# A change to a kernel

A Trainium2 kernel in Tile. Each change is traced through the code before it is run; then its result is given, and at the end why.

## The inputs

From the reference program:

~~~python
kernel_name = 'mk_decoder_preln_d1_seqx_r4_4b78f9'
~~~

The reference program's inputs, by name, type and shape:

~~~text
x: float32 [4, 512, 512]
ctx_1024: float32 [4, 512, 256]
L0_attn_w_qkv: float32 [1536, 512]
L0_attn_w_out: float32 [512, 512]
L0_attn_b_out: float32 [512]
L0_xattn_Wq: float32 [128, 256]
L0_xattn_bq: float32 [128]
L0_xattn_Wk: float32 [128, 256]
L0_xattn_bk: float32 [128]
L0_ffn_Wg: float32 [8, 512, 512]
L0_ffn_Wu: float32 [8, 512, 512]
L0_ffn_Wd: float32 [8, 512, 512]
L0_ffn_Ga: float32 [2, 512, 64]
L0_ffn_Gb: float32 [2, 64, 512]
L0_ffn_Ua: float32 [2, 512, 64]
L0_ffn_Ub: float32 [2, 64, 512]
L0_ffn_Da: float32 [2, 512, 64]
L0_ffn_Db: float32 [2, 64, 512]
L0_ffn_Wr: float32 [512, 8]
L0_ffn_temperature: float32 [1]
~~~

## The kernel

This version passes the check below. Parts that the changes do not touch are left out, as marked.

~~~python
import math
from contextlib import ExitStack
import concourse.bass as bass
import concourse.tile as tile
from concourse import mybir
from concourse.bass import ds, ts
from concourse.masks import make_identity
from concourse._compat import with_exitstack
F32 = mybir.dt.float32
F32R = mybir.dt.float32r
F16 = mybir.dt.float16
BF16 = mybir.dt.bfloat16
# ... lines 13 to 17 left out
PSUM = bass.MemoryType.PSUM
DRAM = bass.MemoryType.DRAM
XN_ACT = True
MAX_DEBT = 2000.0
LEAD = 14
X_FIRST = True
LOAD = 6
PITCH = (1900.0, 1900.0, 1900.0, 1700.0)
# ... lines 26 to 35 stand in the diff
ORDER = [2, 3, 4, 0, 1, 5, 6, 7]
PAIRS_AT = {0: 4, 2: 0, 4: 6}
PLAN_AT = 3
LOAD_AT = 8
WORK_AT = 12
GATHERS = 3
P = 128
TILES = 16
FIRST = 3
SECOND = 2
JOBS = 1
VT = 2 * TILES
TABLE = {
    "upto": P,
    "upto_tile": P,
    "before_tile": P,
# ... lines 52 to 63 left out
def tile_decoder_layer(
    ctx: ExitStack,
# ... lines 66 to 75 left out
    Wg: bass.AP,
    Wu: bass.AP,
    Wd: bass.AP,
    GaT: bass.AP,
    Gb: bass.AP,
    UaT: bass.AP,
    Ub: bass.AP,
    DaT: bass.AP,
    Db: bass.AP,
# ... lines 85 to 88 left out
):
    nc = tc.nc
    B, S, D = x.shape
    C = ctxT.shape[1]
    E = Wg.shape[0]
    NL, R, _ = GaT.shape
    NT = S // P
    ND = D // P
    NC = C // P
    NB = S // P
    HD = 32
    H = D // HD
# ... lines 101 to 103 left out
    const = ctx.enter_context(tc.tile_pool(name="const", bufs=1))
    dram = ctx.enter_context(tc.tile_pool(name="dram", bufs=1, space=DRAM))
    xin = x.rearrange("b (i p) d -> b p i d", p=P)
    xout = out.rearrange("b (i p) d -> b p i d", p=P)
    rows_d = dram.tile([B * S, D + E], F32, name="rows_d")
    aT_d = [dram.tile([P, 2, NT, S], F32R, name=f"aT_d{b}") for b in range(B)]
    w_d = [dram.tile([P, 2, D], F32R, name=f"w_d{n}") for n in range(4 * ND)]
    def dma(dst, src):
        dst, src = (t.bitcast(F32) if t.dtype == F32R else t for t in (dst, src))
        return nc.sync.dma_start(dst, src)
    def split_hi(dst, src):
        nc.scalar.copy(dst, src)
    def split_lo(dst, src, hi):
        nc.vector.tensor_tensor(dst, src, hi.bitcast(F32), ALU.subtract)
    clock = [0.0]
    def spend(moving):
        n = math.prod(moving.shape[1:])
        least = 25.0 if mybir.dt.size(moving.dtype) == 2 else 107.0
        passes = 2 if moving.dtype == F32 else 1
        clock[0] += passes * max(least, n / 2.4)
    def matmul(pm, stationary, moving, start, stop):
        nc.tensor.matmul(pm, stationary, moving, start=start, stop=stop)
        spend(moving)
# ... lines 127 to 134 stand in the diff
            mh, ml = mov(c)
            matmul(pm, sh, mh, start=(c == chunks[0]), stop=False)
            matmul(pm, sh, ml, start=False, stop=False)
            matmul(pm, sl, mh, start=False, stop=(c == chunks[-1]))
            if c != chunks[-1]:
                yield MID
    def run(steps):
        for _ in steps:
            pass
# ... lines 144 to 149 left out
    before = const.tile([P, E, E], F32, name="before")
# ... lines 151 to 155 left out
    bo_sb = const.tile([P, D], F32, name="bo_sb")
    wr_raw = const.tile([P, ND, E], F32, name="wr_raw")
    itemp = const.tile([P, 1], F32, name="itemp")
    def constants():
        dma(bq_sb, bq)
        dma(bk_sb, bk)
        dma(bo_sb, b_out.to_broadcast([P, D]))
        dma(wr_raw, Wr.rearrange("(c p) e -> p c e", p=P))
        dma(itemp, temperature.to_broadcast([P, 1]))
        nc.vector.reciprocal(itemp, itemp)
    chosen = const.tile([P, E, B * NT], BF16, name="chosen")
# ... lines 167 to 169 left out
    tails = ctx.enter_context(ExitStack())
    xrp = tails.enter_context(tc.tile_pool(name="xrp", bufs=1, side="right"))
    half = tails.enter_context(tc.tile_pool(name="half", bufs=2, side="right"))
    tiles = tails.enter_context(tc.tile_pool(name="tiles", bufs=4, side="right"))
    wo = tails.enter_context(tc.tile_pool(name="wo", bufs=4, side="right"))
    work = tails.enter_context(tc.tile_pool(name="work", bufs=3, side="right"))
    stat = tails.enter_context(tc.tile_pool(name="stat", bufs=4, side="right"))
    rt = tails.enter_context(tc.tile_pool(name="rt", bufs=1, side="right"))
    ps_m = tails.enter_context(tc.tile_pool(name="ps_m", bufs=2, space=PSUM, side="right"))
    def pm_tile(name):
        return ps_m.tile([P, 512], F32, tag="pm", name=f"pm_{name}")
    def pair(name, pool):
        return tuple(pool.tile([P, 4, 512], F32R, tag="half", name=f"{name}_{w}") for w in "hl")
    def raw_tile(name):
        return work.tile([P, 512], F32, tag="raw", name=name)
    pm = pm_tile("warm")
    for _ in range(WARM):
        nc.tensor.matmul(pm, warm[:, 0:P], warm, start=True, stop=True)
    xr = {}
    def normed(rows, name):
# ... lines 190 to 192 left out
        st = new([6], "bn")
        mv = new([2], "mv")
        for k, (src, _) in enumerate(rows):
            nc.vector.bn_stats(st[:, k], src)
            nc.vector.bn_aggr(mv[:, k], st[:, k])
# ... lines 198 to 205 left out
        for k, (src, dst) in enumerate(rows):
            scale, bias = t[:, k : k + 1], nm[:, k : k + 1]
            if k % 4 < 2:
                nc.scalar.activation(dst, src, AF.Identity, bias=bias, scale=scale)
            else:
                nc.vector.tensor_scalar(dst, src, scale, bias, ALU.mult, ALU.add)
    def transposed(src, hi, lo, name, chunks=range(ND), psum=pm_tile):
        n = len(chunks)
        pt = psum(f"t{name}")[:, 0 : n * P].rearrange("p (c k) -> p c k", c=n)
        for k, c in enumerate(chunks):
            transpose(pt[:, k, :], src[:, ts(c, P)], ident)
        split_hi(hi, pt)
        split_lo(lo, pt, hi)
    def transposed_tile(src, name):
        t = tiles.tile([P, 2, ND, P], F32R, tag="tile", name=name)
        transposed(src, t[:, 0], t[:, 1], name)
        return t
    def idle(count):
        for _ in range(count):
            yield None
    def router(b, logits):
# ... lines 227 to 231 left out
        nc.vector.tensor_scalar(inh, logits, itemp, -80.0, ALU.mult, ALU.max)
# ... lines 233 to 239 left out
        nc.vector.tensor_scalar(dist, inh, GOLDEN_CENTER, None, ALU.subtract)
# ... lines 241 to 266 left out
        nc.vector.tensor_tensor(
            chosen[:, :, ds(b * NT, NT)],
# ... lines 269 to 284 left out
        dma(rows_d[ds(b * S, S), D : D + E].rearrange("(i p) e -> p i e", p=P), wz)
    current_tails = set()
    projected = set()
    def tail(b):
        shared = {"routed": 0}
        current_tails.update(range(NT))
        split = (range(ND),) if b < B - 1 else (range(ND - 1), range(ND - 1, ND))
        def load():
            shared["logits"] = rt.tile([P, NT, E], F32, tag="logits", name=f"logits_{b}")
            xr[b] = xrp.tile([P, NT, D], F32, tag="xr", name=f"xr{b}")
            tc.keep_in_program_order(dma(xr[b], xin[b]))
            for i in range(NT):
                nc.gpsimd.tensor_tensor(xr[b][:, i, :], xr[b][:, i, :], bo_sb, ALU.add)
            w = [wo.tile([P, 2, D], F32R, tag="wo", name=f"wo{c}_{b}") for c in range(ND)]
            for c in range(ND):
                dma(w[c], w_d[3 * ND + c])
            shared["w"] = w
            aT = pair(f"aTr_{b}", half)
            for k in range(2):
                dma(aT[k], aT_d[b][:, k])
            shared["aT"] = aT
            for i in range(NT):
                shared["o", i] = tiles.tile([P, 2, ND, P], F32R, tag="tile", name=f"oT_{b}_{i}")
        def turn(i, chunks):
            o, t = os_[b][:, i, :, :].rearrange("p h d -> p (h d)"), shared["o", i]
            hi, lo = (t[:, k, ds(chunks[0], len(chunks)), :] for k in range(2))
            transposed(o, hi, lo, f"o_{b}_{i}_{chunks[0]}", chunks)
# ... lines 312 to 316 left out
        def project(i, chunks):
            w, t = shared["w"], shared["o", i]
# ... lines 319 to 321 left out
        def most():
# ... lines 323 to 330 left out
            shared["most"] = True
        def begin():
# ... lines 333 to 335 left out
            for i in range(NT):
                turn(i, split[-1])
                shared[i] = True
                yield
        def chain(i):
            while i not in shared:
                yield clock[0] + 300.0
            aT = shared["aT"]
            row = xr[b][:, i, :]
            def norm(name):
                xn = raw_tile(f"xn{name}")
                normed([(row, xn)], name)
# ... lines 348 to 356 stand in the diff
            yield from pause(EVICTED)
            yield from product(
# ... lines 359 to 367 stand in the diff
                transpose(pt[:, ts(c, P)], xn[:, ts(c, P)], ident)
            xt = work.tile([P, D], F32, tag="xt", name=f"xtf_{b}_{i}", bufs=2)
            nc.scalar.copy(xt, pt)
            yield
            yield from pause(EVICTED)
            pm = pm_tile(f"lg_{b}_{i}")
            for c in range(ND):
                matmul(
                    pm[:, 0:E],
                    xt[:, ts(c, P)],
                    wr_raw[:, c, :],
                    start=(c == 0),
                    stop=(c == ND - 1),
                )
# ... lines 382 to 388 stand in the diff
        return rest if len(split) == 1 else (most(), rest)
    flat = out.rearrange("b s d -> (b s) d")
    ident_of = const.tile([P, E, FIRST + SECOND], I32, name="ident_of")
    held = const.tile([P, E], F32, name="held")
    def slot_tables(pool, name):
        whole = pool.tile([P, sum(TABLE.values())], F32, name=f"tables{name}")
        dma(whole, tables_in)
        tb, at = {}, 0
# ... lines 397 to 401 left out
        for n, k in enumerate(list(TABLE)[0:4]):
            tb[k] = counting[:, ts(n, P)]
        return tb
    class Slots:
        def __init__(self, pool, psum, tb, name):
            self.pool, self.psum, self.tb, self.name = pool, psum, tb, name
        def new(self, shape, dtype, tag, bufs=1):
            self.number = getattr(self, "number", 0) + 1
            return self.pool.tile(
                [P, *shape], dtype, tag=tag, name=f"{tag}{self.name}_{self.number}", bufs=bufs
            )
        def counts(self):
            new, tb = self.new, self.tb
            pm = self.psum(f"counts{self.name}")
            matmul(
                pm[:, 0:P],
                chosen.rearrange("p e a -> p (e a)"),
                tb["upto"],
                start=True,
                stop=True,
            )
            total = new([P], BF16, "total")
            nc.vector.tensor_copy(total, pm[:, P - 1 : P].to_broadcast([P, P]))
            local = new([P], F32, "local")
            nc.scalar.copy(local, pm[:, 0:P])
            yield
            yield from pause(EVICTED)
            pm = self.psum(f"bases{self.name}")
            matmul(pm[:, 0:P], total, tb["upto_tile"], start=True, stop=True)
            matmul(
                pm[:, P : P + 1], tb["before_tile"], total[:, 0:1], start=True, stop=True
            )
            matmul(pm[:, P + 1 : P + 2], tb["same"], total[:, 0:1], start=True, stop=True)
            ends = self.ends = new([E, VT + 1], F32, "ends")
            nc.gpsimd.memset(ends[:, :, 0:1], -1.0)
            first, others = ends[:, :, 1 : TILES + 1], ends[:, :, TILES + 1 : VT + 1]
            nc.vector.tensor_copy(first, pm[:, 0:P].rearrange("p (e a) -> p e a", e=E))
            base = new([2], F32, "base")
            nc.scalar.copy(base, pm[:, P : P + 2])
            nc.vector.tensor_tensor(
                others, tb["end"].rearrange("p (e a) -> p e a", e=E), first, ALU.subtract
            )
            nc.vector.tensor_tensor(
                others,
                others,
                ends[:, :, TILES : TILES + 1].to_broadcast([P, E, TILES]),
                ALU.add,
            )
            self.count = ends[:, :, TILES]
            upto = [new([P], F32, f"upto{w}") for w in range(2)]
            nc.vector.tensor_scalar(upto[0], local, base[:, 0:1], None, ALU.add)
            nc.vector.scalar_tensor_tensor(
                upto[1], tb["number"], base[:, 1:2], upto[0], ALU.add, ALU.subtract
            )
            self.upto = upto
            yield
        def part(self, k0, n, first=None):
            new = self.new
            slot = self.slot = new([n, E], F32, "slot")
            col = self.tb["slot"][:, ds(k0, n)].unsqueeze(2).to_broadcast([P, n, E])
            if first is None:
# ... lines 463 to 475 left out
            for w in range(2):
                at = w * TILES
                nc.vector.tensor_tensor(
# ... lines 479 to 481 left out
                    ALU.subtract,
# ... lines 483 to 485 left out
            for k in range(n):
                pm = self.psum(f"hot{self.name}_{k0}_{k}").bitcast(F32R)
                for w in range(2):
                    transpose(
                        pm[:, ts(w, P)], hot[:, k, w].rearrange("p e a -> p (e a)"), identr
                    )
                t = new([2 * P], F32R, "hotT", bufs=n)
                nc.scalar.copy(t, pm[:, 0 : 2 * P].bitcast(F32))
                self.hots.append(t)
# ... lines 495 to 497 left out
            second = new([n, E], F32, "second")
            nc.vector.tensor_scalar(
                second, tile_of, float(TILES), -float(TILES * P), ALU.is_ge, ALU.mult
            )
            nc.vector.scalar_tensor_tensor(
                tile_of, tile_of, float(P), second, ALU.mult, ALU.add
            )
        def experts(self, e, at):
            new, slot = self.new, self.slot
            n = len(self.hots)
            own = [new([2, P], F32R, f"own{w}", bufs=2) for w in range(2)]
            for w in range(2):
                nc.vector.tensor_tensor(
                    own[w],
                    self.upto[w].unsqueeze(1).to_broadcast([P, 2, P]),
                    self.tb["expert"][:, ds(e, 2)].unsqueeze(2).to_broadcast([P, 2, P]),
                    ALU.mult,
                )
            yield from pause(EVICTED)
            before = new([n, 2], F32, "before", bufs=2)
            for k in range(0, n, 2):
                m = min(2, n - k)
                pm = self.psum(f"upto{self.name}_{e}_{at}_{k}")
                pm = pm.rearrange("p (k e t) -> p k e t", k=2, e=2)
                for q in range(m):
                    for w in range(2):
                        matmul(
                            pm[:, q].rearrange("p e t -> p (e t)"),
                            self.hots[k + q][:, ts(w, P)],
                            own[w].rearrange("p e t -> p (e t)"),
                            start=(w == 0),
                            stop=(w == 1),
                        )
                le = new([2, 2, P], BF16, "le", bufs=2)
                nc.vector.tensor_tensor(
                    le[:, 0:m],
                    pm[:, 0:m],
                    slot[:, ds(k, m), ds(e, 2)].unsqueeze(3).to_broadcast([P, m, 2, P]),
                    ALU.is_le,
                )
                nc.vector.tensor_reduce(before[:, ds(k, m), :], le[:, 0:m], AX.X, ALU.add)
                yield
            nc.vector.tensor_tensor(before, before, self.tile_of[:, :, ds(e, 2)], ALU.add)
            nc.vector.tensor_copy(
                ident_of[:, ds(e, 2), ds(at, n)], before.rearrange("p k e -> p e k")
            )
    def first_lists(pool):
        s = Slots(pool, pm_tile, slot_tables(pool, "1"), "1")
        yield from s.counts()
        yield from s.part(0, FIRST)
        nc.vector.tensor_scalar(held, s.count, float(FIRST * P), None, ALU.min)
        for e in range(0, E, 2):
            yield from s.experts(e, 0)
    order = ORDER
    pools, taken, mids = {}, {}, {}
    merged = [dram.tile([NL * D, D], F32, name=f"merged{k}") for k in range(3)]
    parts = (range(FIRST), range(FIRST, FIRST + SECOND))
    def turned_tile(name):
        return ps_x.tile([P, 512], F32, tag="pt", name=name)
    def gather(idx, name, pool, rows=B * S):
        g = pool.tile([P, D + E], F32R, tag="g", name=f"g{name}", bufs=GATHERS)
# ... lines 559 to 562 left out
            bass.IndirectOffsetOnAxis(ap=idx.bitcast(U32), axis=0),
        )
        return g
    def scatter(idx, y):
        nc.gpsimd.indirect_dma_start(
            flat[:, :],
            bass.IndirectOffsetOnAxis(ap=idx.bitcast(U32), axis=0),
            y[:, :],
            None,
            compute_op=ALU.add,
        )
    def raw_weights(e, pool, low_pool, psum):
        raws = []
        for k, w in enumerate((Wg, Wu, Wd)):
            raw = pool.tile([P, ND, D], F32, tag="wraw", name=f"wraw{e}_{k}")
            dma(raw, w[e].rearrange("(c p) f -> p c f", p=P))
            if e < NL:
                a, bb = ((GaT, Gb), (UaT, Ub), (DaT, Db))[k]
                low = lambda t, dt: low_pool.tile([P, 2, D], dt, tag=t, name=f"{t}{e}_{k}", bufs=1)
                both = low("lraw", F32)
                for n in range(2):
                    dma(both[ds(n * R, R), 0, :], a[e])
                    dma(both[ds(n * R, R), 1, :], bb[e])
                hi, lo = low("lhi", F32R), low("llo", F32R)
                split_hi(hi, both)
                split_lo(lo, both, hi)
                st = low_pool.tile([P, D], F32R, tag="lst", name=f"lst{e}_{k}", bufs=1)
                nc.vector.tensor_copy(st[0:R, :], hi[0:R, 0, :].bitcast(F32))
                nc.vector.tensor_copy(st[R:P, :], lo[R:P, 0, :].bitcast(F32))
                for c in range(ND):
                    pl = psum(f"lr_{e}_{k}_{c}")
                    matmul(pl, st[:, ts(c, P)], hi[:, 1, :], start=True, stop=False)
                    matmul(
                        pl, hi[0:R, 0, ts(c, P)], lo[0:R, 1, :], start=False, stop=True
                    )
                    nc.vector.tensor_tensor(raw[:, c, :], raw[:, c, :], pl, ALU.add)
# ... lines 599 to 607 stand in the diff
            if k < 2:
                src = raws[k][:, :, ts(f, P)]
                hi3, lo3 = (t.rearrange("p (c f) -> p c f", c=ND) for t in (hi, lo))
            else:
                src, hi3, lo3 = raws[k][:, f, :], hi, lo
            split_hi(hi3, src)
            split_lo(lo3, src, hi3)
            pieces[k, f] = (hi3, lo3)
        return pieces
    def rows_in(e, h):
        n = len(parts[h])
        xt = [
            pools[h].tile([P, ND, n * P], F32R, tag=f"xt{w}", name=f"xt{w}_{e}_{h}", bufs=1)
            for w in "hl"
        ]
        scales = []
        for i, k in enumerate(parts[h]):
            g = gather(ident_of[:, e, k : k + 1], f"_{e}_{k}", pools[h], (B - 1 + h) * S)
            pt = turned_tile(f"xt_{e}_{k}")
            for c in range(ND):
                transpose(pt.bitcast(F32R)[:, ts(c, P)], g[:, ts(c, P)], identr)
            pt3 = pt.rearrange("p (c k) -> p c k", c=ND)
            hi, lo = (t[:, :, ts(i, P)] for t in xt)
            split_hi(hi, pt3)
            split_lo(lo, pt3, hi)
            wcol = pools[0].tile([P, 1], F32, tag="wcol", name=f"wcol_{e}_{k}", bufs=12)
            nc.gpsimd.tensor_copy(wcol, g.bitcast(F32)[:, D + e : D + e + 1])
            scales.append(wcol)
            yield
        taken[e, h] = xt, scales
    def up(e, h, w):
        n = len(parts[h]) * P
        xt = taken[e, h][0]
        mid = mids[e, h] = []
        for f in range(ND):
            pg = ps_g.tile([P, S], F32, tag="pg", name=f"pg_{e}_{h}_{f}")[:, 0:n]
            pu = ps_g.tile([P, S], F32, tag="pu", name=f"pu_{e}_{h}_{f}")[:, 0:n]
            for k, p in ((0, pg), (1, pu)):
                hi, lo = w[k, f]
                yield from mm3(
                    p,
                    lambda c: (hi[:, c, :], lo[:, c, :]),
                    lambda c: (xt[0][:, c, :], xt[1][:, c, :]),
                    range(ND),
                )
                yield
            sg = pools[0].tile([P, n], F32, tag="sg", name=f"sg_{e}_{h}_{f}", bufs=3)
            nc.scalar.activation(sg, pg, AF.Silu)
            nc.vector.tensor_tensor(sg, sg, pu, ALU.mult)
            hi, lo = (
                pools[h].tile([P, n], F32R, tag="mid", name=f"mid{w_}_{e}_{h}_{f}", bufs=2 * ND)
                for w_ in "hl"
            )
            split_hi(hi, sg)
            split_lo(lo, sg, hi)
            mid.append((hi, lo))
    def down(e, h, w):
        mid, scales = mids[e, h], taken[e, h][1]
        for i, k in enumerate(parts[h]):
            po = ps_o.tile([P, D], F32, tag="po", name=f"pd_{e}_{k}")
            run(mm3(
                po,
                lambda f: (mid[f][0][:, ts(i, P)], mid[f][1][:, ts(i, P)]),
                lambda f: w[2, f],
                range(ND),
            ))
            y = pools[1].tile([P, D], F32, tag="y", name=f"y_{e}_{k}", bufs=4)
            nc.scalar.activation(y, po, AF.Copy, scale=scales[i])
            scatter(ident_of[:, e, k : k + 1], y)
    class Jobs:
        def __init__(self, pool, lists):
            new = lambda shape, name, dtype=F32: pool.tile([P, *shape], dtype, name=f"jobs_{name}")
            self.lists = lists
            more = new([E], "more")
            nc.vector.tensor_tensor(more, lists.count, held, ALU.subtract)
# ... lines 683 to 687 left out
            nc.vector.tensor_scalar(more, more, -float(SECOND), 0.0, ALU.add, ALU.max)
# ... lines 689 to 699 left out
            nc.vector.scalar_tensor_tensor(
                self.base, behind, -float(P), held, ALU.mult, ALU.add
            )
            self.tokens = []
            for w in range(2):
                t = new([P], f"tokens{w}", F32R)
                nc.vector.tensor_copy(t, lists.upto[w])
                self.tokens.append(t)
        def plan(self, number, small, psum):
            lists, tb = self.lists, self.lists.tb
            names = iter(range(1000))
            def new(shape, dtype=F32):
                n = next(names)
                return small.tile([P, *shape], dtype, tag=f"job{n}", name=f"job{n}_{len(made)}")
            made.append(None)
# ... lines 715 to 761 left out
            second = new([1])
# ... lines 763 to 775 left out
            nc.vector.tensor_scalar(row_f, tb["slot"][:, 0:ND], e, None, ALU.add)
# ... lines 777 to 790 left out
        def load(self, ks, pool):
            row = self.state[2]
            for k in ks:
                w = (Wg, Wu, Wd)[k]
                raw = pool.tile([P, ND, D], F32, tag="wraw", name=f"job_w{k}_{len(made)}")
# ... lines 796 to 809 left out
        def work(self):
            new, psum, row, g, scale, idx = self.state
# ... lines 812 to 833 left out
    fill = []
    ready = {}
    current = []
    def step():
# ... lines 838 to 841 left out
        while k < len(fill):
# ... lines 843 to 845 left out
            got = next(fill[k], fill)
# ... lines 847 to 856 left out
    def steps_while(condition):
        while condition():
            if not step():
                clock[0] += 100.0
    os_ = {}
    done = set()
    last_tail = []
    with ExitStack() as s1:
        att = s1.enter_context(tc.tile_pool(name="att", bufs=1))
        aw = s1.enter_context(tc.tile_pool(name="aw", bufs=2))
        ast = s1.enter_context(tc.tile_pool(name="ast", bufs=3))
# ... lines 868 to 871 left out
        ps_t = s1.enter_context(tc.tile_pool(name="ps_t", bufs=2, space=PSUM))
# ... lines 873 to 890 left out
        def weight(b, n, tag="w"):
# ... lines 892 to 895 left out
            hi, lo = w[:, 0, :], w[:, 1, :]
            if n < 2 * ND:
                g, k = n // 2, n % 2
                if n in (2, 3):
                    raw = tiles.tile([P, D], F32, tag="tile", name=f"wraw{n}")
                else:
                    raw = raw_tile(f"wraw{n}")
                src = w_qkvT[:, ds(k * D + g * P, P)].rearrange("(c p) f -> p c f", p=P)
# ... lines 904 to 909 left out
            elif n < 3 * ND:
                raw = raw_tile(f"wraw{n}")
# ... lines 912 to 914 left out
            else:
                c = n - 3 * ND
                raw = raw_tile(f"wraw{n}")
# ... lines 918 to 931 left out
            sums = ps_t.tile([P, S], F32, tag="st", name="scales")
# ... lines 933 to 965 left out
            row = ps_t.tile([P, S], F32, tag="st", name="scale_row")
# ... lines 967 to 971 left out
            return ps_t.tile([P, S], F32, tag="st", name=f"st_{name}")
        def input_norm(b):
            hl = xTa[b] = pair(f"xTa_{b}", xap)
            step = NT if b == 0 else 2
            for i0 in range(0, NT, step):
                turn = range(i0, i0 + step)
                if b == 0:
                    x0 = half.tile([P, NT, D], F32, tag="half", name="x0")
                    raws = {i: x0[:, i, :] for i in turn}
                else:
                    raws = {
                        i: xap.tile([P, D], F32, tag="xa", name=f"x_{b}_{i}", bufs=2) for i in turn
                    }
                for i in turn:
                    got = dma(raws[i], xin[b, :, i, :])
# ... lines 987 to 990 left out
                for i in turn:
                    transposed(
# ... lines 993 to 996 left out
                        psum=st_tile if b == 0 and i < 2 else pm_tile,
# ... lines 998 to 1002 left out
        def project_qk(b, g):
# ... lines 1004 to 1008 left out
            for k in range(2):
# ... lines 1010 to 1015 left out
                if b == 0 and g == 0:
                    dst = (qst, kst)[k][0]
# ... lines 1018 to 1039 left out
        def project_v(b):
            vm[b] = []
            w = [weight(b, 2 * ND + c) for c in range(ND)]
            for i in range(NB):
# ... lines 1044 to 1047 left out
                yield from mm3(
                    pm,
                    lambda c: (xTa[b][0][:, c, ts(i, P)], xTa[b][1][:, c, ts(i, P)]),
# ... lines 1051 to 1054 left out
                nc.scalar.copy(v[:, :, 0:HD], v3)
                nc.vector.tensor_tensor(v[:, :, HD + 1 : VW], v3, v[:, :, 0:HD], ALU.subtract)
                yield
            vm[b].append(None)
        exs = {}
        def score_units(n):
            q_, k_ = qst[n % RING], kst[n % RING]
            nm = ast.tile([P, NT, 2, NB], F32, tag="nm", name=f"nm_{n}")
            for h in range(2):
                for i in range(NT):
                    sp = ps_s.tile([P, S], F32, tag="s", name=f"s_{n}_{h}_{i}")
                    matmul(
                        sp,
                        q_[0 : 3 * HD, h, ts(i, P)],
# ... lines 1069 to 1079 left out
                    if h == 1 and i == NT - 1:
                        mx = maxes[n % 2]
                        nc.vector.tensor_copy(mx[:, :, :, 0:NB], nm)
                        nc.vector.tensor_tensor(
# ... lines 1084 to 1086 left out
                            ALU.subtract,
                        )
                        low = ast.tile([P, NT, 2], F32, tag="low", name=f"low_{n}")
                        nc.vector.tensor_reduce(low, nm, AX.X, ALU.min)
                        ex = ast.tile([P, NT, 2, NB], F32, tag="ex", name=f"ex_{n}")
                        nc.vector.tensor_tensor(
                            ex, low.unsqueeze(3).to_broadcast([P, NT, 2, NB]), nm, ALU.subtract
# ... lines 1094 to 1098 left out
            if n == 0:
                pt = ps_t.tile([P, S], F32, tag="st", name="mx_0").bitcast(F32R)
            else:
                pt = pm_tile(f"mx_{n}").bitcast(F32R)
            for i in range(NT):
                transpose(
                    pt[0 : 2 * HD, ts(i, P)], mx[:, i, :, :].rearrange("p h r -> p (h r)"), identr
                )
            for h in range(2):
                nc.scalar.copy(
                    q_[3 * HD : 3 * HD + 2 * NB, h, :], pt[ds(h * HD, 2 * NB), :].bitcast(F32)
                )
        def all_scores():
            late = None
            for n in range(len(pairs)):
                units = score_units(n)
                for u in range(UNITS):
                    next(units)
                    if late is not None and next(late, late) is late:
                        late = None
                    yield
                if n == 0:
                    run(units)
                else:
                    late = units
            run(late)
        def value_units():
            pend = []
            avs = {}
            def values(n, h, j, ph, pl, ow, bw):
# ... lines 1129 to 1136 left out
                for i in range(NT):
                    o = av[:, i, j % 2, :]
                    matmul(o, ph[:, ts(i, P)], v[:, 0 : HD + 1], start=True, stop=False)
                    matmul(
                        o[:, 0:HD], ph[:, ts(i, P)], v[:, HD + 1 : VW], start=False, stop=False
                    )
                    matmul(o, pl[:, ts(i, P)], v[:, 0 : HD + 1], start=False, stop=True)
                if j % 2 == 0:
                    return
                js = ds(j - 1, 2)
                w = bw[:, :, h, js]
                nc.vector.tensor_tensor(w, exs[n][:, :, h, js], av[:, :, :, HD], ALU.mult)
                nc.vector.tensor_tensor(
                    ow[:, :, js, :],
                    av[:, :, :, 0:HD],
                    w.unsqueeze(3).to_broadcast([P, NT, 2, HD]),
# ... lines 1153 to 1162 stand in the diff
                        done.add(q)
                    if h == 1:
                        rl = ast.tile([P, NT, 2], F32, tag="rl", name=f"rl_{n}")
                        nc.vector.tensor_reduce(rl, bw, AX.X, ALU.add)
                        nc.vector.reciprocal(rl, rl)
                        og = os_[b][:, :, ds(2 * q, 2), :]
                        nc.gpsimd.tensor_tensor(
                            og, og, rl.unsqueeze(3).to_broadcast([P, NT, 2, HD]), ALU.mult
                        )
            for n, (b, q) in enumerate(pairs):
# ... lines 1173 to 1176 left out
                for h in range(2):
                    ow = aw.tile([P, NT, NB, HD], F32, tag="ow", name=f"ow_{n}_{h}")
                    for j in range(NB):
                        if len(pend) > LAG:
                            values(*pend.pop(0))
                        st = ps_t.tile([P, S], F32, tag="st", name=f"st_{n}_{h}_{j}")
                        matmul(
                            st,
                            k_[0 : 3 * HD + 2 * NB, h, ts(j, P)],
                            q_[0 : 3 * HD + 2 * NB, h, :],
# ... lines 1187 to 1198 stand in the diff
                values(*pend.pop(0))
        wx = att.tile([P, 2, 2, NC, P], F32R, tag="wx", name="wx")
        def cross_projections():
            for k, src in enumerate((WqT, WkT)):
                raw = raw_tile(f"wx{k}_raw")[:, 0 : NC * P].rearrange("p (c d) -> p c d", c=NC)
                dma(raw, src.rearrange("(c p) d -> p c d", p=P))
                split_hi(wx[:, k, 0], raw)
                split_lo(wx[:, k, 1], raw, wx[:, k, 0])
        def cross_weights(b):
            def hl_tile(name):
                return tiles.tile([P, 2, S], F32R, tag="tile", name=f"{name}_{b}")
            cT = [hl_tile(f"cT{c}") for c in range(NC)]
            for c in range(NC):
                raw = raw_tile(f"cr_{b}_{c}")
                dma(raw, ctxT[b, ts(c, P), :])
                split_hi(cT[c][:, 0, :], raw)
                split_lo(cT[c][:, 1, :], raw, cT[c][:, 0, :])
            yield from pause(EVICTED)
            qk = [hl_tile("qx"), hl_tile("kx")]
            for k, bias in enumerate((bq_sb, bk_sb)):
# ... lines 1219 to 1227 left out
                split_hi(qk[k][:, 0, :], full)
                split_lo(qk[k][:, 1, :], full, qk[k][:, 0, :])
# ... lines 1230 to 1233 left out
            def turn(i):
                transposed(
                    ps[i], aT[0][:, :, ts(i, P)], aT[1][:, :, ts(i, P)], f"x_{b}_{i}"
                )
            for i in range(NT):
                pm = pm_tile(f"xs_{b}_{i}")
                yield from mm3(
                    pm,
                    lambda c: (qk[0][:, 0, ts(i, P)], qk[0][:, 1, ts(i, P)]),
# ... lines 1243 to 1252 left out
                ps.append(p)
# ... lines 1254 to 1259 left out
            for w in range(2):
                dma(aT_d[b][:, w], aT[w])
# ... lines 1262 to 1268 left out
        run(input_norm(0))
        run(project_qk(0, 0))
# ... lines 1271 to 1273 left out
        def score(upto):
            nonlocal scored
            while scored < upto:
                next(scores, None)
                scored += 1
        score(UNITS + 1)
        run(project_v(0))
        crossed = set()
        def cross_stream(batches):
            for b in batches:
                while current_tails:
                    yield clock[0] + 300.0
                yield from cross_weights(b)
                crossed.add(b)
        def last():
            while current_tails or B - 1 not in crossed:
                yield clock[0] + 300.0
            most, rest = tail(B - 1)
            last_tail.extend(rest)
            yield from first_lists(lists)
            while len(done) < SPLIT_AFTER:
                yield clock[0] + 300.0
# ... lines 1296 to 1304 left out
        with ExitStack():
            stacked = 2
            values = value_units()
            due = clock[0]
            for u in range(len(pairs) * UNITS):
                b = u // (H * NB)
                if u % (H * NB) == 0:
                    if b == 0:
                        fill.extend((rest(), cross_stream(CROSS[0])))
                    if b + 1 < B:
                        steps_while(lambda: len(vm.get(b, ())) <= NB)
                        fill.append(project(b + 1))
                if b > 0 and u % (H * NB) == LAG + 1:
                    steps_while(lambda: b - 1 not in crossed)
                    fill[0:0] = tail(b - 1)
                    fill.append(cross_stream(CROSS[b]))
                    if b == B - 1:
                        steps_while(lambda: len(vm.get(b, ())) <= NB)
                        proj.close()
                        lists = s1.enter_context(tc.tile_pool(name="lists", bufs=1))
                        fill.append(last())
                while stacked < len(pairs) and UNITS * stacked <= u + LEAD + LOAD:
                    m = pairs[stacked]
                    if (m[0], m[1] // 2, 1) not in scr:
                        if UNITS * stacked > u + UNITS + 3:
                            break
                        steps_while(lambda: (m[0], m[1] // 2, 1) not in scr)
                    stack(stacked)
                    stacked += 1
                if u % (H * NB) == 0:
                    steps_while(lambda: len(vm.get(b, ())) <= NB)
                due = max(due + PITCH[b], clock[0] - MAX_DEBT)
                next(values)
# ... lines 1338 to 1343 left out
                while clock[0] < due and step():
                    pass
                clock[0] = max(clock[0], due - PITCH[b] + LEAST_PITCH)
            run(scores)
            run(values)
            steps_while(lambda: fill)
    sl = ctx.enter_context(ExitStack())
    slp = sl.enter_context(tc.tile_pool(name="slp", bufs=1))
    s3 = ctx.enter_context(ExitStack())
    wraw = s3.enter_context(tc.tile_pool(name="wraw", bufs=2))
    wsp = s3.enter_context(tc.tile_pool(name="wsp", bufs=WSP))
    pools[0] = s3.enter_context(tc.tile_pool(name="ffn0", bufs=1))
    ps_g = s3.enter_context(tc.tile_pool(name="ps_g", bufs=2, space=PSUM))
    ps_x = s3.enter_context(tc.tile_pool(name="ps_x", bufs=2, space=PSUM))
# ... lines 1358 to 1386 stand in the diff
        if n == PLAN_AT:
            jobs = Jobs(slp, second)
            nc.gpsimd.memset(number, 0.0)
            jobs.plan(number, pools["low"], turned_tile)
        if n == LOAD_AT:
            jobs.load((0, 1), pools["job"])
        if n == WORK_AT:
            jobs.load((2,), wraw)
            jobs.work()
        if n in PAIRS_AT:
            run(second.experts(PAIRS_AT[n], FIRST))
        if 0 < n and n + 1 < len(units):
# ... lines 1399 to 1406 stand in the diff
    count = nc.values_load(jobs.count[0:1, :], min_val=0, max_val=E * TILES)
    with tc.If(count > JOBS):
        with ExitStack() as s4:
            jp = s4.enter_context(tc.tile_pool(name="jobs", bufs=2))
            ps_j = s4.enter_context(tc.tile_pool(name="ps_j", bufs=4, space=PSUM))
            nc.vector.memset(number, float(JOBS))
            with tc.For_i(JOBS, count, 1):
                jobs.plan(
                    number, jp, lambda name: ps_j.tile([P, 512], F32, tag="job", name=name)
# ... lines 1416 to 1419 left out
_OUTS = [((4, 512, 512), "float32")]
# ... lines 1421 to 1423 left out
    same = e[:, None] == e[None, :]
# ... lines 1425 to 1436 left out
def kernel(**inputs):
# ... lines 1438 to 1446 left out
    laid_out = {
# ... lines 1448 to 1456 left out
        "Wg": plain("L0_ffn_Wg"),
        "Wu": plain("L0_ffn_Wu"),
        "Wd": plain("L0_ffn_Wd"),
        "GaT": turned("L0_ffn_Ga"),
        "Gb": plain("L0_ffn_Gb"),
        "UaT": turned("L0_ffn_Ua"),
        "Ub": plain("L0_ffn_Ub"),
        "DaT": turned("L0_ffn_Da"),
        "Db": plain("L0_ffn_Db"),
# ... lines 1466 to 1471 left out
    for name, value in laid_out.items():
        a = _np.ascontiguousarray(value)
        arrays[f"in_{name}_dram"] = a
        args.append(
            nc.dram_tensor(
                f"in_{name}_dram", a.shape, _mybir.dt.from_np(a.dtype), kind="ExternalInput"
            ).ap()
        )
    for i, (shape, dtype) in enumerate(_OUTS):
        dt = _mybir.dt.from_np(_np.dtype(dtype))
        args.append(nc.dram_tensor(f"out_{i}_dram", shape, dt, kind="ExternalOutput").ap())
# ... lines 1483 to 1485 left out
    got = tuple(r.results[0][f"out_{i}_dram"] for i in range(len(_OUTS)))
    return got[0]
~~~

## The check

Each version is built for the chip and then run in the instruction-level simulator with its race detector on. The run must end, and the outputs must be finite and agree with the reference within bounds. A version can fail by a data race, a semaphore race, a deadlock, NaN or inf, wrong values, a read of memory that it has not written, or a refusal by the build. The simulator fills memory that was never written with NaN and refuses most reads of bytes that still belong to an earlier tile. Tile gives a tile its slot at its first write; tiles of one tag take their slots in the order in which the code first writes them, while other ready work may be reordered; a deadlock over slots is found when the kernel is built.

## Change 1, to the kernel above

~~~diff
--- before.py
+++ after.py
@@ -26,10 +26,15 @@
 LEAST_PITCH = 1300.0
 NORMED = 6000.0
 EVICTED = 1500.0
-LAG = 3
+LAG = 4
 VM_BUFS = 8
 MID = "mid"
 WSP = 24
+LATE = 26
+LATE2 = 32
+LATE_PL = (3,)
+PBUFS = 5
+P32BUFS = 3
 WARM = 32
 SPLIT_AFTER = 6
 CROSS = ((0,), (1,), (2,), (3,))
@@ -127,8 +132,10 @@
     def transpose(pt, src, unit):
         nc.tensor.transpose(pt, src, unit)
         clock[0] += 54.0 * (1 if src.dtype == F32R else 2)
+    waits = [True]
     def pause(ns):
-        yield clock[0] + ns
+        if waits[0]:
+            yield clock[0] + ns
     def mm3(pm, stat, mov, chunks):
         for c in chunks:
             sh, sl = stat(c)
@@ -348,9 +355,12 @@
                 return xn
             yield from pause(EVICTED)
             yield from project(i, split[-1])
+            projected.add(i)
+            if not waits[0]:
+                yield
             xn = norm(f"x_{b}_{i}")
-            projected.add(i)
-            yield
+            if waits[0]:
+                yield
             yield from pause(NORMED)
             t = transposed_tile(xn, f"x_{b}_{i}")
             yield
@@ -359,9 +369,12 @@
                 i, t, lambda c: (aT[0][:, c, :], aT[1][:, c, :]), range(ND), f"px_{b}_{i}"
             )
             dma(xout[b, :, i, :], row)
+            if not waits[0]:
+                yield
             xn = norm(f"f_{b}_{i}")
             dma(rows_d[ds((b * NT + i) * P, P), 0:D], xn)
-            yield
+            if waits[0]:
+                yield
             yield from pause(NORMED)
             pt = pm_tile(f"tf_{b}_{i}")
             for c in range(ND):
@@ -382,7 +395,8 @@
             nc.scalar.copy(shared["logits"][:, i, :], pm[:, 0:E])
             shared["routed"] += 1
             if shared["routed"] == NT:
-                router(b, shared["logits"])
+                with tc.high_priority() if b == B - 1 else ExitStack():
+                    router(b, shared["logits"])
             current_tails.discard(i)
             yield
         rest = [begin()] + [chain(i) for i in range(NT)]
@@ -599,9 +613,10 @@
                 dma(merged[k][ds(e * D, D), :].rearrange("(c p) f -> p c f", p=P), raw)
             raws.append(raw)
         return raws
-    def load_expert(e):
+    def load_expert(e, visit=""):
         pieces = {}
         raws = raw_weights(e, wraw, pools.get("low"), turned_tile)
+        e = f"{e}{visit}"
         for k, f in [(k, f) for f in range(ND) for k in range(2)] + [(2, f) for f in range(ND)]:
             hi = wsp.tile([P, D], F32R, tag="w", name=f"wh{e}_{k}_{f}")
             lo = wsp.tile([P, D], F32R, tag="w", name=f"wl{e}_{k}_{f}")
@@ -1153,10 +1168,11 @@
                     ALU.mult,
                 )
                 if j == NB - 1:
-                    nc.gpsimd.tensor_tensor(
+                    eng = nc.vector if n >= LATE else nc.gpsimd
+                    eng.tensor_tensor(
                         ow[:, :, 0:2, :], ow[:, :, 0:2, :], ow[:, :, 2:4, :], ALU.add
                     )
-                    nc.gpsimd.tensor_tensor(
+                    eng.tensor_tensor(
                         os_[b][:, :, head, :], ow[:, :, 0, :], ow[:, :, 1, :], ALU.add
                     )
                     if h == 1 and b == B - 1:
@@ -1187,12 +1203,13 @@
                             start=True,
                             stop=True,
                         )
-                        p32 = aw.tile([P, S], F32, tag="p32", name=f"p32_{n}_{h}_{j}", bufs=3)
+                        p32 = aw.tile([P, S], F32, tag="p32", name=f"p32_{n}_{h}_{j}", bufs=P32BUFS)
                         nc.scalar.activation(p32, st, AF.Exp, scale=SCALE)
-                        ph = aw.tile([P, S], F16, tag="ph", name=f"ph_{n}_{h}_{j}", bufs=4)
+                        ph = aw.tile([P, S], F16, tag="ph", name=f"ph_{n}_{h}_{j}", bufs=PBUFS)
                         nc.scalar.activation(ph, st, AF.Exp, scale=SCALE)
-                        pl = aw.tile([P, S], F16, tag="pl", name=f"pl_{n}_{h}_{j}", bufs=4)
-                        nc.gpsimd.tensor_tensor(pl, p32, ph, ALU.subtract)
+                        pl = aw.tile([P, S], F16, tag="pl", name=f"pl_{n}_{h}_{j}", bufs=PBUFS)
+                        eng = nc.vector if n >= LATE2 and j in LATE_PL else nc.gpsimd
+                        eng.tensor_tensor(pl, p32, ph, ALU.subtract)
                         pend.append((n, h, j, ph, pl, ow, bw))
                         yield
             while pend:
@@ -1358,29 +1375,35 @@
     w = {order[0]: load_expert(order[0])}
     second = Slots(slp, turned_tile, slot_tables(slp, "2"), "2")
     def early():
-        while len(projected) < NT:
-            yield clock[0] + 300.0
         yield from rows_in(order[0], 0)
         yield from pause(NORMED)
         yield from up(order[0], 0, w[order[0]])
-    projected.clear()
-    with ExitStack():
-        fill.extend(last_tail)
-        fill.append(early())
-        steps_while(lambda: fill)
+    waits[0] = False
+    run(last_tail.pop(0))
+    def stage(stream):
+        while True:
+            got = next(stream, stream)
+            if got is not MID:
+                return got is not stream
+    while last_tail:
+        last_tail[:] = [t for t in last_tail if stage(t)]
+    run(early())
+    waits[0] = True
     tails.close()
     s2 = ctx.enter_context(ExitStack())
     pools[1] = s2.enter_context(tc.tile_pool(name="ffn1", bufs=1, side="right"))
     pools["job"] = s2.enter_context(tc.tile_pool(name="job", bufs=2, side="right"))
     pools["low"] = s2.enter_context(tc.tile_pool(name="low", bufs=1, side="right"))
     ps_o = s2.enter_context(tc.tile_pool(name="ps_o", bufs=2, space=PSUM, side="right"))
-    run(second.counts())
-    run(second.part(0, SECOND, held))
-    run(second.experts(order[0], FIRST))
     number = slp.tile([P, 1], F32, name="number")
     assert JOBS == 1
-    units = [(e, h) for e in order for h in range(2)]
+    units = [(order[0], 0)] + [(e, h) for e in order[1:] for h in range(2)] + [(order[0], 1)]
+    w[order[1]] = load_expert(order[1])
     run(rows_in(*units[1]))
+    with tc.high_priority():
+        run(second.counts())
+        run(second.part(0, SECOND, held))
+        run(second.experts(order[0], FIRST))
     for n, (e, h) in enumerate(units):
         if n > 0:
             run(up(e, h, w[e]))
@@ -1399,8 +1422,8 @@
             run(rows_in(*units[n + 1]))
         if n > 0:
             down(*units[n - 1], w[units[n - 1][0]])
-        if h == 0 and n + 2 < len(units):
-            w[units[n + 2][0]] = load_expert(units[n + 2][0])
+        if n > 0 and n + 2 < len(units) and units[n + 2][0] != units[n + 1][0]:
+            w[units[n + 2][0]] = load_expert(units[n + 2][0], "" if n + 3 < len(units) else "again")
     down(*units[-1], w[units[-1][0]])
     s2.close()
     s3.close()
~~~

### Trace

1. Inventory of the diff, in order.
 - Constants: LAG 3 to 4; PBUFS 5, P32BUFS 3, LATE, LATE2, LATE_PL.
 - `pause`: yields only if `waits[0]`.
 - `chain`: yields moved around the two `norm` calls; `projected.add` moved up. Touches tags raw, tile, pm, xt.
 - `router` under `tc.high_priority()` for the last batch.
 - `load_expert`: a visit suffix on the wh/wl names.
 - `ow` adds and the `pl` subtract go to VectorE late; ph and pl get 5 slots.
 - After attention: `early()` loses its wait, `last_tail` is driven by `stage` round robin, `second.*` moves later, `units` is reordered, and load conditions change.

2. LAG. At a unit's start `len(pend) > 4` pops one, leaving 4, and the new ph/pl make 5 live, against PBUFS = 5. Tail insertion is at `u % (H * NB) == LAG + 1`, u = 5. Unit −1 of the old batch is popped at u = 4, because five entries exist at that start. `os_` of the previous batch is therefore complete in code order. Extra space is 2 KiB if the two buffers share one pool copy each (512 × 2 bytes × 2 tags); the total cannot be formed.

3. VectorE operands. `ow`, `os_`, `p32`, `ph`, `pl` are SBUF tiles starting at partition 0, so the two inputs share a quadrant. The engine swap is legal, and Tile supplies the waits between engines.

4. Unit order. ORDER gives units (2,0), (3,0), (3,1), (4,0), (4,1), (0,0), (0,1), (1,0), (1,1), (5,0), (5,1), (6,0), (6,1), (7,0), (7,1), (2,1). Loads: 3 before the loop; n=1 loads 4, n=3 loads 0, n=5 loads 1, n=7 loads 5, n=9 loads 6, n=11 loads 7, n=13 loads 2 "again". Each precedes its `up`. Second-list ids: experts 2,3 before the loop, 4,5 at n=0, 0,1 at n=2, 6,7 at n=4. The first h=1 reads are expert 3 at n=1, expert 4 at n=3 and expert 0 at n=5, all later than the writes.

5. Does the raw name `wraw2_0`, now used twice, get refused? `transposed(..., f"x_{b}_{i}")` in the cross weights and `transposed_tile(xn, f"x_{b}_{i}")` already create two tiles `pm_tx_{b}_{i}` in ps_m in the passing kernel. A repeated name is tolerated.

6. Tag mid, `bufs=2 * ND` = 8. `up(3,0)` at n=1 follows `up(2,0)` in the same pool, and `down(2,0)` comes later in the code. Mid of (3,0) waits for `down(2,0)`. That needs w[2]'s down pieces, the finished mids and scales, po and y, none behind the mid of (3,0); up's matmuls sit in pg/pu, a different tag. Ready work may go first, so no cycle. The last pair (7,1), (2,1) in pools[1] has the same form and resolves the same way.

7. Tag w, 24 slots: an expert takes 16 + 8. Load 3's first 16 use the slots freed by `up(2,0)`; its last 8 wait for `down(2,0)`. At n=11 load 7 precedes the job's wraw at n=12. Its Wu raw frees once `up(6,1)`, which is earlier in the code, gives back 16 slots. `work` is mostly left out; its printed state line takes `new` and `psum` from the plan.

8. Now the tail driver. `run(last_tail.pop(0))` finishes `begin()`, setting `shared[i]` for i = 0..3. Four chains remain. `stage` advances one chain up to its next yield that is not MID, and the comprehension gives each chain one stage per pass. All four have the same number of yields, so they stay in lockstep even if the left-out parts of `project` or `product` yield.

9. With `waits[0]` False the yields of a chain are: after `projected.add(i)`; after `t = transposed_tile(...)`; after `dma(xout...)`; after `nc.scalar.copy(xt, pt)`; and the final one. Tag tile: oT_3_i is last read in `project`, a pass before `transposed_tile`, so 4 slots suffice. Tag raw: each xn is consumed in its own stage, and 3 slots suffice.

10. The pass containing `pt = pm_tile(f"tf_{b}_{i}")` runs norm, transposes and `nc.scalar.copy(xt, pt)` for i = 0, 1, 2, 3. Only the following pass runs `pm = pm_tile(f"lg_{b}_{i}")` and the matmuls reading `xt[:, ts(c, P)]`. Does the slot count carry four live xt tiles? The line is `xt = work.tile([P, D], F32, tag="xt", ..., bufs=2)`: two slots.
 - xt_3_0 and xt_3_1 take both slots; their copies free tf_3_0 and tf_3_1.
 - xt_3_2 needs xt_3_0 released, and xt_3_0's last reader is the lg_3_0 matmul.
 - Can lg_3_0 run early, as `down(2,0)` could in step 6? It needs a pm slot. ps_m has `bufs=2`, and all `pm_tile` calls share tag pm. Code order of first writes is tf_3_0, tf_3_1, tf_3_2, tf_3_3, lg_3_0.
 - tf_3_2 and tf_3_3 take the two pm slots. tf_3_2 is released only after its copy into xt_3_2, tf_3_3 only after its copy into xt_3_3. Both copies are blocked on xt slots.

 So lg_3_0 waits for a pm slot, pm waits for the xt_3_2 copy, xt_3_2 waits for xt_3_0, and xt_3_0 waits for lg_3_0. The circle is closed.

11. Does another order break it? First writes of tag pm follow the code, so lg_3_0 cannot pass tf_3_2 and tf_3_3. `tc.high_priority()` covers only the router, after the last lg. In the old driver the same yield existed, but the clocked pauses (`pause(NORMED)`, `pause(EVICTED)`) and the fill list staggered the chains. With `waits[0] = False` that stagger is removed.

12. Remaining places. `early()` without its wait gathers `rows_d` rows below 3·512 for h=0, independent of the last batch. `wcol` has at most 3 + 3 + 2 live of 12. `stage` ends correctly on the stream sentinel.

13. Weighing: steps 2 to 7 and 12 give no fault in the printed lines. Step 10 gives a circular wait over the xt and pm slots which depends on no timing, only on code order and the counts 2, 2 and 4. It should be met during the build's slot scheduling, before any simulation. The forecast is a deadlock.

Verdict before the run: it deadlocks (chance of passing: 10 in 100).

### Result

The version deadlocked.

~~~text
DeadlockException: Deadlock detected!
Tile xtf_3_2_11220 (needed by I-11221, InstTensorCopy from kernel.py::383) is waiting for a slot of tag 'xt' of pool 'work' (bufs=2); all of that tag's slots are held by xtf_3_0_11170, xtf_3_1_11195.
Tile pm_lg_3_0_11247 (needed by I-11248, InstMatmult from kernel.py::130) is waiting for a slot of tag 'pm' of pool 'ps_m' (bufs=2); all of that tag's slots are held by pm_tf_3_2_11215, pm_tf_3_3_11240.
Tile wraw4_1_11895 (needed by I-11896, InstDMACopy from kernel.py::118) is waiting for a slot of tag 'wraw' of pool 'wraw' (bufs=2); all of that tag's slots are held by wraw3_2_11515, wraw4_0_11893.
Tile g_0_0_12755 (needed by I-12758, InstDMACopy from kernel.py::573) is waiting for a slot of tag 'g' of pool 'ffn0' (bufs=3); all of that tag's slots are held by g_4_0_12096, g_4_1_12109, g_4_2_12122.
Tile wh3_2_0_11549 (needed by I-11551, InstTensorCopy from kernel.py::120) is waiting for a slot of tag 'w' of pool 'wsp' (bufs=24); all of that tag's slots are held by wh2_2_0_10931, wh2_2_1_10935, wh2_2_2_10939, wh2_2_3_10943, wh3_0_0_11517, wh3_0_1_11525, wh3_0_2_11533, wh3_0_3_11541, wh3_1_0_11521, wh3_1_1_11529, wh3_1_2_11537, wh3_1_3_11545, wl2_2_0_10932, wl2_2_1_10936, wl2_2_2_10940, wl2_2_3_10944, wl3_0_0_11518, wl3_0_1_11526, wl3_0_2_11534, wl3_0_3_11542, wl3_1_0_11522, wl3_1_1_11530, wl3_1_2_11538, wl3_1_3_11546.
Tile midh_3_0_0_11708 (needed by I-11710, InstTensorCopy from kernel.py::120) is waiting for a slot of tag 'mid' of pool 'ffn0' (bufs=8); all of that tag's slots are held by midh_2_0_0_11387, midh_2_0_1_11420, midh_2_0_2_11453, midh_2_0_3_11486, midl_2_0_0_11388, midl_2_0_1_11421, midl_2_0_2_11454, midl_2_0_3_11487.
Tile sg_3_0_3_11804 (needed by I-11805, InstActivation from kernel.py::670) is waiting for a slot of tag 'sg' of pool 'ffn0' (bufs=3); all of that tag's slots are held by sg_3_0_0_11705, sg_3_0_1_11738, sg_3_0_2_11771.
[cut]
~~~

## Trying a fix

Step 10 found this circle: the message names `xtf_3_2` blocked by `xtf_3_0` and `xtf_3_1` (2 slots), and `pm_lg_3_0` blocked by `pm_tf_3_2` and `pm_tf_3_3`. Each chain must read its `xt` before the next fills one; guarding the yield needs no space.

~~~diff
--- before.py
+++ after.py
@@ -382,5 +382,6 @@
             xt = work.tile([P, D], F32, tag="xt", name=f"xtf_{b}_{i}", bufs=2)
             nc.scalar.copy(xt, pt)
-            yield
+            if waits[0]:
+                yield
             yield from pause(EVICTED)
             pm = pm_tile(f"lg_{b}_{i}")
~~~

With the guard, first writes of tag pm run tf_3_0, lg_3_0, tf_3_1, lg_3_1 and so on. Each `xt` is read before a later chain needs its slot, so two slots of each tag suffice and no space is added. The waits on w, mid, wraw and g should be followers, since pools opened after `tails.close()` reuse its space. A second fault in the left-out lines of `work` or in the reordered loads may still show. Chance of passing: 77 in 100.

The patched version passed the check.

The pass confirms that putting each chain's copy and logits into one stage removes the build's deadlock, and no fault in `work` or the reordered loads showed; the patched version was not run on a chip. The patch cures the fault. It gives up, for all four chains, the yield that let other chains' instructions stand between copy and logits; the last two chains could have kept it within two slots. So the try's sentence that each chain must read its `xt` before the next fills one is stricter than the two slots require. `bufs=4` on xt is another place, its space unproven.

## Why change 1 failed

The deciding rule is the setting's: tiles of one tag are first written in code order, so ready work cannot take a pm slot ahead of an earlier-coded tile of that tag. With `waits[0] = False`, `stage` takes all four chains to the yield after `nc.scalar.copy(xt, pt)` before any of them writes its logits tile. Before the change, the pauses and the fill list drove the chains instead, and `while len(projected) < NT` held back only `early()`; how `step` picked is not printed.

On a chip. The build stops while the instructions are being ordered, so no program exists and nothing reaches a chip.

The trace in hindsight. Step 10 decided it, and it holds. Step 11 is false where it says that `tc.high_priority()` covers only the router: the diff also puts `run(second.counts())`, `run(second.part(0, SECOND, held))` and `run(second.experts(order[0], FIRST))` under it. These also come after the last lg in the code, so the forecast stands.

Step 11's account of why the old driver avoided the cycle rests on `step`, which is partly left out.

The patched version leaves the order of `up`, `down` and the loads as the change set it, and it passed, so the waits on mid, w and wraw in the message were no cycle of their own. That bears out steps 6 and 7 for these tags. Step 5's repeated raw name was no obstacle either.

To carry over. When generators are re-driven in lockstep, count for each yield the tiles live across it in all streams against their tag's slots. Then check whether the tile that would release them shares another full tag, first written in code order.
